# A change to a kernel

A Trainium2 kernel in Tile. Each change is traced through the code before it is run; then its result is given, and at the end why.

## The inputs

From the reference program:

~~~python
kernel_name = 'mk_conv_attn_hybrid_d2_conv_nchw256_a6ef21'
~~~

The reference program's inputs, by name, type and shape:

~~~text
x: float32 [4, 256, 64, 64]
L0_conv_Wq: float32 [256, 256]
L0_conv_bq: float32 [256]
L0_conv_Wk: float32 [256, 256]
L0_conv_bk: float32 [256]
L0_conv_Wv: float32 [256, 256]
L0_conv_bv: float32 [256]
L0_conv_Wo: float32 [256, 256]
L0_conv_bo: float32 [256]
L1_attn_Wp: float32 [128, 256]
L1_attn_bp: float32 [128]
L1_attn_Wg: float32 [1, 128]
L1_ffn_router_w: float32 [8, 256]
L1_ffn_w1: float32 [8, 256, 256]
L1_ffn_b1: float32 [8, 256]
L1_ffn_w2: float32 [8, 256, 256]
L1_ffn_b2: float32 [8, 256]
~~~

## The kernel

This version passes the check below.

~~~python
from contextlib import ExitStack
import concourse.bass as bass
import concourse.tile as tile
from concourse import mybir
from concourse.masks import make_identity
from concourse._compat import with_exitstack
FP = mybir.dt.float32
AF = mybir.ActivationFunctionType
ALU = mybir.AluOpType
AX = mybir.AxisListType
PSUM = bass.MemoryType.PSUM
P = 128
NEG = -1.0e30
def steps(*gens):
    for g in gens:
        yield from g
@with_exitstack
def hybrid_block_kernel(ctx: ExitStack, tc: tile.TileContext, ins: dict, out: bass.AP):
    nc = tc.nc
    x = ins["x"]
    B, C, HW = x.shape
    W = 64
    NC = C // P
    TB = 512
    NT = TB // P
    NBI = HW // TB
    NB = B * NBI
    E = ins["w1b"].shape[0]
    WIN = 64
    GRP = C // 32
    SCALE = float(C) ** -0.5
    XBUFS = 3
    TBUFS = 4
    XW = TB + 2 * W
    AHEAD = NBI
    FETCH = 3
    I32, U32 = mybir.dt.int32, mybir.dt.uint32
    ENG = mybir.EngineType
    GROUPS = (4, 8, 8, 6, 4, 2)
    MOST = max(GROUPS)
    assert sum(GROUPS) == NB
    where = [(k, j) for k, n in enumerate(GROUPS) for j in range(n)]
    slots_of = [2 * n * TB // P + E - 1 for n in GROUPS]
    SLOTS = max(slots_of)
    ROOM = MOST * TB + P
    IN_RANGE = "a slot's expert and row are computed on the chip from counts of a known sum"
    const = ctx.enter_context(tc.tile_pool(name="const", bufs=1))
    xsp = ctx.enter_context(tc.tile_pool(name="xsp", bufs=4))
    xp = ctx.enter_context(tc.tile_pool(name="xp", bufs=XBUFS))
    xtp = ctx.enter_context(tc.tile_pool(name="xtp", bufs=TBUFS))
    vp = ctx.enter_context(tc.tile_pool(name="vp", bufs=3))
    w1p = ctx.enter_context(tc.tile_pool(name="w1p", bufs=1))
    w2p = ctx.enter_context(tc.tile_pool(name="w2p", bufs=2))
    w3p = ctx.enter_context(tc.tile_pool(name="w3p", bufs=3))
    w4p = ctx.enter_context(tc.tile_pool(name="w4p", bufs=4))
    slotp = ctx.enter_context(tc.tile_pool(name="slotp", bufs=3))
    rowp = ctx.enter_context(tc.tile_pool(name="rowp", bufs=FETCH + 1))
    w1sp = ctx.enter_context(tc.tile_pool(name="w1sp", bufs=3))
    hbm = ctx.enter_context(tc.tile_pool(name="hbm", bufs=1, space=bass.MemoryType.DRAM))
    ps_a = ctx.enter_context(tc.tile_pool(name="ps_a", bufs=5, space=PSUM))
    ps_s = ctx.enter_context(tc.tile_pool(name="ps_s", bufs=3, space=PSUM))
    xt, xT = {}, {}
    def load_x(g):
        if g >= NB:
            return
        b, i = divmod(g, NBI)
        t = xp.tile([P, NC, XW], FP, tag="x", name=f"x_{g}")
        lo, hi = max(0, i * TB - W), min(HW, i * TB + TB + W)
        at = lo - (i * TB - W)
        nc.sync.dma_start(
            t[:, :, at : at + hi - lo], x[b, :, lo:hi].rearrange("(c p) n -> p c n", p=P)
        )
        xt[g] = t
    def load_xT(g):
        if g >= NB:
            return
        b, i = divmod(g, NBI)
        t = xtp.tile([P, NT, C], FP, tag="xT", name=f"xT_{g}")
        nc.sync.dma_start(
            t, ins["xT"][b, i * TB : (i + 1) * TB, :].rearrange("(t p) c -> p t c", p=P)
        )
        xT[g] = t
    stats = {}
    def channel_stats(g):
        if g >= NB:
            return
        b, i = divmod(g, NBI)
        pool, tag = (xtp, "xT") if g < NBI and g % 3 else (xsp, "xs")
        t = pool.tile([P, NC, TB], FP, tag=tag, name=f"xs_{g}")
        nc.sync.dma_start(
            t, x[b, :, i * TB : (i + 1) * TB].rearrange("(c p) n -> p c n", p=P)
        )
        if i == 0:
            stats[b] = w2p.tile([P, NC, NBI, 6], FP, tag="stats", name=f"stats_{b}")
        for c in range(NC):
            nc.vector.bn_stats(stats[b][:, c, i, :], t[:, c, :])
    for g in range(NBI):
        channel_stats(g)
    for g in range(XBUFS):
        load_x(g)
    def load_const(name, shape, src):
        t = const.tile(shape, FP, tag=name, name=name)
        nc.scalar.dma_start(t, src)
        return t
    def proj_w(*names):
        t = w2p.tile([P, len(names), NC, C], FP, tag="back", name=names[0])
        for n, name in enumerate(names):
            nc.scalar.dma_start(t[:, n], ins[name].rearrange("(c p) o -> p c o", p=P))
        return (t[:, n] for n in range(len(names)))
    wqT, wkT = proj_w("WqT", "WkT")
    wvT, wo = proj_w("WvT", "Wo")
    bq, bk, bv = (load_const(n, [P, NC], ins[n]) for n in ("bq", "bk", "bv"))
    outb = const.tile([P, C], FP, tag="outb", name="outb")
    nc.scalar.dma_start(outb, ins["bo"].partition_broadcast(P))
    A = ins["WpT"].shape[1]
    wpr = const.tile([P, NC, A + E], FP, tag="wpr", name="wpr")
    nc.scalar.dma_start(wpr[:, :, 0:A], ins["WpT"].rearrange("(c p) a -> p c a", p=P))
    nc.scalar.dma_start(wpr[:, :, A:], ins["rwT"].rearrange("(c p) e -> p c e", p=P))
    bp = load_const("bp", [P, A], ins["bp"].partition_broadcast(P))
    wg = load_const("wg", [P, A], ins["wg"].partition_broadcast(P))
    F1 = NC * C
    w1b = const.tile([P, E, F1 + NC], FP, tag="w1b", name="w1b")
    w2 = const.tile([P, E, NC, C], FP, tag="w2", name="w2")
    b2b = const.tile([P, E, C], FP, tag="b2b", name="b2b")
    def load_experts():
        nc.sync.dma_start(w1b, ins["w1b"].rearrange("e p n -> p e n"))
        for e in range(E):
            nc.sync.dma_start(w2[:, e], ins["w2"][e].rearrange("(c p) f -> p c f", p=P))
        nc.sync.dma_start(b2b, ins["b2"].partition_broadcast(P))
    ident = const.tile([P, P], FP, tag="ident", name="ident")
    make_identity(nc, ident)
    nhalf = const.tile([P, 4], FP, tag="nhalf", name="nhalf")
    nc.gpsimd.memset(nhalf, -0.5)
    gavg = const.tile([P, P], FP, tag="gavg", name="gavg")
    nc.gpsimd.memset(gavg, 1.0 / GRP)
    gview = gavg.rearrange("p (j k) -> p j k", k=GRP)
    nc.gpsimd.affine_select(
        out=gview, in_=gview, compare_op=ALU.is_ge, fill=0.0,
        base=0, pattern=[[-GRP, P // GRP], [0, GRP]], channel_multiplier=1,
    )
    nc.gpsimd.affine_select(
        out=gview, in_=gview, compare_op=ALU.is_ge, fill=0.0,
        base=GRP - 1, pattern=[[GRP, P // GRP], [0, GRP]], channel_multiplier=-1,
    )
    NK = 4 * W
    mask = const.tile([P, NK], FP, tag="mask", name="mask")
    nc.gpsimd.memset(mask, NEG)
    pads = const.tile([P, 3], FP, tag="pads", name="pads")
    nc.gpsimd.memset(pads, NEG)
    for r in range(2):
        part = mask[r * W : (r + 1) * W]
        near = part[:, r * W : (r + 3) * W].rearrange("p (a w) -> p a w", w=W)
        nc.gpsimd.memset(near, 0.0)
        for sign in (1, -1):
            nc.gpsimd.affine_select(
                out=near, in_=near, compare_op=ALU.is_ge, fill=NEG,
                base=1, pattern=[[0, 3], [-sign, W]], channel_multiplier=sign,
            )
        for edge in (0, W - 1):
            nc.gpsimd.affine_select(
                out=pads[r * W : (r + 1) * W], in_=pads[r * W : (r + 1) * W],
                compare_op=ALU.not_equal, fill=0.0,
                base=-edge, pattern=[[0, 3]], channel_multiplier=1,
            )
    logits = []
    for n in range(4):
        t = const.tile([P, NK + 3], FP, tag=f"logits_{n}", name=f"logits_{n}")
        nc.gpsimd.tensor_copy(t[:, NK:], pads)
        logits.append(t)
    band = const.tile([P, P], FP, tag="band", name="band")
    nc.gpsimd.memset(band, 1.0)
    nc.gpsimd.affine_select(
        out=band, in_=band, compare_op=ALU.is_ge, fill=0.0,
        base=0, pattern=[[1, P]], channel_multiplier=-1,
    )
    nc.gpsimd.affine_select(
        out=band, in_=band, compare_op=ALU.is_ge, fill=0.0,
        base=WIN - 1, pattern=[[-1, P]], channel_multiplier=1,
    )
    bandp = const.tile([P, P], FP, tag="bandp", name="bandp")
    nc.gpsimd.memset(bandp, 1.0)
    nc.gpsimd.affine_select(
        out=bandp, in_=bandp, compare_op=ALU.is_ge, fill=0.0,
        base=WIN - 1 - P, pattern=[[-1, P]], channel_multiplier=1,
    )
    before_ = const.tile([P, P], FP, tag="before", name="before")
    nc.gpsimd.memset(before_, 1.0)
    nc.gpsimd.affine_select(
        out=before_, in_=before_, compare_op=ALU.is_gt, fill=0.0,
        base=0, pattern=[[1, P]], channel_multiplier=-1,
    )
    ones = const.tile([P, P], FP, tag="ones", name="ones")
    nc.gpsimd.memset(ones, 1.0)
    zero = const.tile([P, C], FP, tag="zero", name="zero")
    nc.gpsimd.memset(zero, 0.0)
    def iota(name, shape, pattern, base=0, by_partition=0):
        t = const.tile(shape, FP, tag=name, name=name)
        nc.gpsimd.iota(
            t, pattern=pattern, base=base, channel_multiplier=by_partition,
            allow_small_or_imprecise_dtypes=True,
        )
        return t
    favour = iota("favour", [P, NT, E], [[0, NT], [-1, E]], base=E)
    region = iota("region", [P, E], [[ROOM, E]])
    steps_of = iota("steps_of", [P, E, MOST * NT], [[0, E], [P, MOST * NT]])
    upto = const.tile([P, E, E], FP, tag="upto", name="upto")
    nc.gpsimd.memset(upto, 1.0)
    nc.gpsimd.affine_select(
        out=upto, in_=upto, compare_op=ALU.is_ge, fill=0.0,
        base=0, pattern=[[1, E], [-1, E]], channel_multiplier=0,
    )
    slot_no = iota("slot_no", [1, SLOTS], [[1, SLOTS]])
    def rsqrt(out_, var, eps, n, name):
        ve = w4p.tile([P, 4], FP, tag="ve", name=f"ve_{name}")
        nc.vector.tensor_scalar_add(ve[:, :n], var, eps)
        nc.gpsimd.tensor_tensor(out_, ve[:, :n], nhalf[:, :n], ALU.pow)
    qk = const.tile([P, NC, C], FP, tag="qk", name="qk")
    qb = const.tile([P, NC], FP, tag="qb", name="qb")
    vo = const.tile([P, NC, C + 1], FP, tag="vo", name="vo")
    qbk = const.tile([P, 1], FP, tag="qbk", name="qbk")
    bqb = w2p.tile([P, 2, NC, P], FP, tag="xl_tok", name="bqb")
    for ci in range(NC):
        nc.vector.tensor_copy(bqb[:, 0, ci, :], bq[:, ci : ci + 1].to_broadcast([P, P]))
        nc.vector.tensor_copy(bqb[:, 1, ci, :], bv[:, ci : ci + 1].to_broadcast([P, P]))
    def product(dst, pairs, n, name):
        ps = ps_a.tile([P, n], FP, tag="a", name=f"pw_{name}")
        for k, (lhsT, rhs) in enumerate(pairs):
            nc.tensor.matmul(ps, lhsT, rhs, start=(k == 0), stop=(k == NC - 1))
        return ps
    for c in range(NC):
        cols = slice(c * P, (c + 1) * P)
        both = range(NC)
        ps = product(qk, [(wqT[:, o, cols], wkT[:, o, :]) for o in both], C, f"qk{c}")
        nc.vector.tensor_scalar_mul(qk[:, c, :], ps, SCALE)
        ps = product(qb, [(wkT[:, o, cols], bq[:, o : o + 1]) for o in both], 1, f"qb{c}")
        nc.vector.tensor_scalar_mul(qb[:, c : c + 1], ps, SCALE)
        ps = product(vo, [(wvT[:, o, cols], wo[:, o, :]) for o in both], C, f"vo{c}")
        nc.vector.tensor_copy(vo[:, c, 0:C], ps)
        ps = product(vo, [(wqT[:, o, cols], bk[:, o : o + 1]) for o in both], 1, f"u{c}")
        nc.vector.tensor_scalar_mul(vo[:, c, C : C + 1], ps, SCALE)
    ps = product(qbk, [(bqb[:, 0, o, :], bk[:, o : o + 1]) for o in range(NC)], 1, "qbk")
    nc.vector.tensor_scalar_mul(qbk, ps, SCALE)
    ps = product(outb, [(bqb[:, 1, o, :], wo[:, o, :]) for o in range(NC)], C, "outb")
    nc.vector.tensor_add(outb, outb, ps)
    mean_c = const.tile([P, P], FP, tag="mean_c", name="mean_c")
    nc.gpsimd.memset(mean_c, 1.0 / C)
    ps = product(wpr, [(mean_c, wpr[:, ci, :]) for ci in range(NC)], A + E, "wpr")
    for ci in range(NC):
        nc.vector.tensor_sub(wpr[:, ci, :], wpr[:, ci, :], ps)
    norm = {}
    def image_norm(b):
        mv = w2p.tile([P, NC, 2], FP, tag="imv", name=f"imv_{b}")
        for c in range(NC):
            nc.vector.bn_aggr(mv[:, c, :], stats[b][:, c].rearrange("p i s -> p (i s)"))
        mean = w2p.tile([P, NC], FP, tag="imean", name=f"imean_{b}")
        nc.vector.tensor_copy(mean, mv[:, :, 0])
        gm = ps_a.tile([P, NC], FP, tag="a", name=f"gm_{b}")
        nc.tensor.matmul(gm, gavg, mean, start=True, stop=True)
        spread = w2p.tile([P, NC], FP, tag="ispread", name=f"ispread_{b}")
        nc.vector.tensor_sub(spread, mean, gm)
        nc.vector.tensor_mul(spread, spread, spread)
        nc.vector.tensor_add(spread, spread, mv[:, :, 1])
        gv = ps_a.tile([P, NC], FP, tag="a", name=f"gv_{b}")
        nc.tensor.matmul(gv, gavg, spread, start=True, stop=True)
        rg = w2p.tile([P, NC], FP, tag="irg", name=f"irg_{b}")
        rsqrt(rg, gv, 1e-5, NC, f"g{b}")
        vc = w2p.tile([P, NC], FP, tag="ivc", name=f"ivc_{b}")
        nc.vector.tensor_mul(vc, rg, rg)
        nc.vector.tensor_mul(vc, vc, mv[:, :, 1])
        rc = w2p.tile([P, NC], FP, tag="irc", name=f"irc_{b}")
        rsqrt(rc, vc, 1e-5, NC, f"c{b}")
        nc.vector.tensor_mul(rc, rc, rg)
        norm[b] = (mean, rc)
    xn, vt, v0, qt, ct = {}, {}, {}, {}, {}
    def produce(g):
        if g >= NB:
            return
        b, i = divmod(g, NBI)
        if i == 0:
            image_norm(b)
        mean, rc = norm[b]
        t = xn[g] = xt.pop(g)
        lo = W if i == 0 else 0
        hi = XW - W if i == NBI - 1 else XW
        for c in range(NC):
            nc.vector.tensor_scalar(
                t[:, c, lo:hi], t[:, c, lo:hi], mean[:, c : c + 1], rc[:, c : c + 1],
                ALU.subtract, ALU.mult,
            )
        if lo:
            nc.gpsimd.memset(t[:, :, 0:lo], 0.0)
        if hi < XW:
            nc.gpsimd.memset(t[:, :, hi:XW], 0.0)
        yield
        v = vp.tile([P, NT, C + 1], FP, tag="v", name=f"v_{g}")
        vt[g] = v
        if i == 0:
            v0[b] = w1p.tile([P, C + 1], FP, tag="v0", name=f"v0_{b}")
        for j in range(0 if i == 0 else 1, NT + 1):
            ps = ps_a.tile([P, C + 1], FP, tag="a", name=f"psv_{g}_{j}")
            for ci in range(NC):
                nc.tensor.matmul(
                    ps, t[:, ci, j * P : (j + 1) * P], vo[:, ci, :],
                    start=(ci == 0), stop=(ci == NC - 1),
                )
            nc.scalar.copy(v[:, j - 1, :] if j else v0[b], ps)
            if j == 2:
                yield
        yield
        first = v0[b] if i == 0 else vt[g - 1][:, NT - 1, :]
        qdotb = w2p.tile([P, NT], FP, tag="qdotb", name=f"qdotb_{g}")
        ct[g] = qdotb
        H = P // 2
        nc.gpsimd.tensor_scalar(
            qdotb[0:H, 0:1], first[H:P, C : C + 1], qbk[H:P], None, ALU.add
        )
        nc.gpsimd.tensor_scalar(
            qdotb[0:H, 1:NT], v[H:P, 0 : NT - 1, C], qbk[H:P], None, ALU.add
        )
        nc.gpsimd.tensor_scalar(qdotb[H:P, :], v[0:H, :, C], qbk[0:H], None, ALU.add)
        q = w2p.tile([P, NC, TB], FP, tag="q", name=f"q_{g}")
        qt[g] = q
        for co in range(NC):
            ps = ps_a.tile([P, TB], FP, tag="a", name=f"psq_{g}_{co}")
            for ci in range(NC):
                nc.tensor.matmul(
                    ps, qk[:, ci, co * P : (co + 1) * P], t[:, ci, W : W + TB],
                    start=(ci == 0), stop=(ci == NC - 1),
                )
            nc.scalar.activation(q[:, co, :], ps, AF.Identity, bias=qb[:, co : co + 1])
            if co == NC - 1:
                nc.vector.tensor_add(
                    xT[g], xT[g], outb.unsqueeze(1).to_broadcast([P, NT, C])
                )
            yield
    def token_norm(srcs, name):
        mv = w2p.tile([P, NT, 2], FP, tag="tmv", name=f"tmv_{name}")
        for t, src in enumerate(srcs):
            st = w4p.tile([P, 6], FP, tag="tst", name=f"tst_{name}_{t}")
            nc.vector.bn_stats(st, src)
            nc.vector.bn_aggr(mv[:, t, :], st)
        rstd = w2p.tile([P, NT], FP, tag="trstd", name=f"trstd_{name}")
        rsqrt(rstd, mv[:, :, 1], 1e-5, NT, name)
        return mv, rstd
    wxs, sums, table, norm1 = {}, {}, {}, {}
    hots, rowfs, combs, shifts, gathered = {}, {}, {}, {}, {}
    rows_in, rows_out, kept = {}, {}, {}
    chosens, tokens = {}, {}
    latest = []
    def paced(inst):
        if latest:
            tc.add_manual_dep(
                inst.ins, latest[-1].name,
                mybir.DependencyInfo(mybir.DependencyClass.Sync, mybir.DependencyReason.DATA),
                reason="pace of the indirect transfers",
            )
        return inst
    def attend(g):
        if g >= NB:
            return
        b, i = divmod(g, NBI)
        t_, v, q, x1T = xn.pop(g), vt[g], qt.pop(g), xT[g]
        first = v0[b] if i == 0 else vt[g - 1][:, NT - 1, :]
        def softmax(pair):
            top = w4p.tile([P, 2], FP, tag="stop", name=f"stop_{g}_{pair}")
            rows = []
            for u in range(2):
                t = pair + u
                ps = ps_a.tile([P, NK], FP, tag="a", name=f"pss_{g}_{t}")
                for ci in range(NC):
                    nc.tensor.matmul(
                        ps, q[:, ci, t * P : (t + 1) * P], t_[:, ci, t * P : t * P + NK],
                        start=(ci == 0), stop=(ci == NC - 1),
                    )
                s = logits[t]
                nc.vector.tensor_tensor_reduce(
                    out=s[:, 0:NK], in0=ps, in1=mask, scale=1.0, scalar=pads[:, 0:1],
                    op0=ALU.add, op1=ALU.max, accum_out=top[:, u : u + 1],
                )
                rows.append(s)
            qdotb = ct[g][:, pair : pair + 2]
            nc.vector.tensor_add(top, top, qdotb)
            nc.vector.tensor_sub(top, qdotb, top)
            pe = w2p.tile([P, 2, NK + 3], FP, tag="pe", name=f"pe_{g}_{pair}")
            den = w4p.tile([P, 2], FP, tag="den", name=f"den_{g}_{pair}")
            for u in range(2):
                nc.scalar.activation(
                    pe[:, u, :], rows[u], AF.Exp, bias=top[:, u : u + 1],
                    accum_out=den[:, u : u + 1],
                )
            nc.vector.reciprocal(den, den)
            return pe, den
        def apply(pair, pe, den):
            pt = ps_a.tile([P, 2, 2, P], FP, tag="a", name=f"ptp_{g}_{pair}")
            for u in range(2):
                for j in range(2):
                    nc.tensor.transpose(pt[:, u, j, :], pe[:, u, j * P : (j + 1) * P], ident)
            pT = w2p.tile([P, 2, 2, P], FP, tag="pT", name=f"pT_{g}_{pair}")
            latest.append(nc.scalar.copy(pT, pt).ins)
            yield
            ps = ps_a.tile([P, 2, C], FP, tag="a", name=f"psc_{g}_{pair}")
            for u in range(2):
                t = pair + u
                vals = (v[:, t - 1, 0:C] if t else first[:, 0:C], v[:, t, 0:C])
                for j in range(2):
                    nc.tensor.matmul(
                        ps[:, u, :], pT[:, u, j, :], vals[j], start=(j == 0), stop=(j == 1)
                    )
            for u in range(2):
                nc.vector.scalar_tensor_tensor(
                    x1T[:, pair + u, :], ps[:, u, :], den[:, u : u + 1], x1T[:, pair + u, :],
                    ALU.mult, ALU.add,
                )
            yield
        got = [softmax(0)]
        yield
        got.append(softmax(2))
        yield
        yield from apply(0, *got[0])
        yield from apply(2, *got[1])
        load_x(g + XBUFS)
        norm1[g] = token_norm([x1T[:, t, :] for t in range(NT)], f"a{g}")
    def tail(g):
        if not 0 <= g < NB:
            return
        b, i = divmod(g, NBI)
        x1T = xT.pop(g)
        xc = w2p.tile([P, NC, TB], FP, tag="xc", name=f"xc_{g}")
        for c in range(NC):
            pt = ps_a.tile([P, TB], FP, tag="a", name=f"ptx_{g}_{c}")
            for t in range(NT):
                nc.tensor.transpose(
                    pt[:, t * P : (t + 1) * P], x1T[:, t, c * P : (c + 1) * P], ident
                )
            nc.scalar.copy(xc[:, c, :], pt)
        yield
        mv, rstd = norm1.pop(g)
        pj = w2p.tile([P, NT, A], FP, tag="pj", name=f"pj_{g}")
        y8 = w2p.tile([P, NT, E], FP, tag="y8", name=f"y8_{g}")
        for pair in range(0, NT, 2):
            ps = ps_a.tile([P, 2, A + E], FP, tag="a", name=f"psp_{g}_{pair}")
            for u in range(2):
                t = pair + u
                for ci in range(NC):
                    nc.tensor.matmul(
                        ps[:, u, :], xc[:, ci, t * P : (t + 1) * P], wpr[:, ci, :],
                        start=(ci == 0), stop=(ci == NC - 1),
                    )
            for u in range(2):
                t = pair + u
                nc.vector.scalar_tensor_tensor(
                    pj[:, t, :], ps[:, u, 0:A], rstd[:, t : t + 1], bp, ALU.mult, ALU.add
                )
            nc.vector.tensor_copy(y8[:, pair : pair + 2, :], ps[:, :, A:])
            yield
        nc.scalar.activation(pj, pj, AF.Tanh)
        nc.vector.tensor_mul(pj, pj, wg.unsqueeze(1).to_broadcast([P, NT, A]))
        z = w2p.tile([P, NT], FP, tag="z", name=f"z_{g}")
        nc.vector.tensor_reduce(z, pj, AX.X, ALU.add)
        yield
        wx = w2p.tile([P, NT, C + 1 + E], FP, tag="wx", name=f"wx_{g}")
        wxs[g] = wx
        nc.scalar.activation(z, z, AF.Exp, scale=-1.0)
        nc.vector.tensor_scalar_add(z, z, 1.0)
        nc.vector.reciprocal(wx[:, :, C], z)
        gr = w2p.tile([P, NT], FP, tag="gr", name=f"gr_{g}")
        nc.vector.tensor_mul(gr, wx[:, :, C], rstd)
        for t in range(NT):
            nc.vector.tensor_scalar(
                wx[:, t, 0:C], x1T[:, t, :], mv[:, t, 0:1], gr[:, t : t + 1],
                ALU.subtract, ALU.mult,
            )
        nc.vector.tensor_mul(
            wx[:, :, C + 1 :], y8, gr.unsqueeze(2).to_broadcast([P, NT, E])
        )
        yield
        t2 = x1T
        lg = w2p.tile([P, NT, E], FP, tag="lg", name=f"lg_{g}")
        for t in range(NT):
            ps = ps_a.tile([P, C + 1 + E], FP, tag="a", name=f"psw_{g}_{t}")
            before = wx[:, t - 1, :] if t else (wxs[g - 1][:, NT - 1, :] if i else None)
            nc.tensor.matmul(ps, band, wx[:, t, :], start=True, stop=before is None)
            if before is not None:
                nc.tensor.matmul(ps, bandp, before, start=False, stop=True)
            rden = w4p.tile([P, 1], FP, tag="rden", name=f"rden_{g}_{t}")
            nc.vector.reciprocal(rden, ps[:, C : C + 1])
            nc.vector.scalar_tensor_tensor(
                t2[:, t, :], ps[:, 0:C], rden, x1T[:, t, :], ALU.mult, ALU.add
            )
            nc.vector.scalar_tensor_tensor(
                lg[:, t, :], ps[:, C + 1 :], rden, y8[:, t, :], ALU.mult, ALU.add
            )
            if t == 1:
                yield
        mv, rstd = token_norm([t2[:, t, :] for t in range(NT)], f"f{g}")
        tok = w2p.tile([P, NT, C], FP, tag="xl_tok", name=f"tok_{g}")
        for t in range(NT):
            nc.vector.tensor_scalar(
                tok[:, t, :], t2[:, t, :], mv[:, t, 0:1], rstd[:, t : t + 1],
                ALU.subtract, ALU.mult,
            )
        scale = w2p.tile([P, 2, NT], FP, tag="scale", name=f"scale_{g}")
        nc.vector.tensor_scalar_add(scale[:, 0, :], rstd, 1.0)
        nc.vector.scalar_tensor_tensor(
            scale[:, 1, :], mv[:, :, 0], -1.0, rstd, ALU.mult, ALU.mult
        )
        for t in range(NT):
            nc.scalar.activation(
                t2[:, t, :], t2[:, t, :], AF.Identity,
                scale=scale[:, 0, t : t + 1], bias=scale[:, 1, t : t + 1],
            )
        kept[g] = hbm.tile([P, NT, C], FP, tag=f"kept_{g}", name=f"kept_{g}")
        nc.sync.dma_start(kept[g], t2)
        load_xT(g + TBUFS)
        yield
        all_e = [P, NT, E]
        k, j = where[g]
        if j == 0:
            hots[k] = w3p.tile([P, MOST, 2, NT, E], FP, tag="hot", name=f"hot_{k}")
            rowfs[k] = w3p.tile([P, MOST, 2, NT], FP, tag="rowf", name=f"rowf_{k}")
            combs[k] = w3p.tile([P, MOST, 2, NT], FP, tag="comb", name=f"comb_{k}")
        hot, rowf, comb = hots[k][:, j], rowfs[k][:, j], combs[k][:, j]
        best = w2p.tile([P, 2, NT], FP, tag="best", name=f"best_{g}")
        for c in range(2):
            nc.vector.tensor_reduce(best[:, c, :], lg, AX.X, ALU.max)
            at = w2p.tile(all_e, FP, tag="at", name=f"at_{g}_{c}")
            nc.vector.tensor_tensor(
                at, lg, best[:, c, :].unsqueeze(2).to_broadcast(all_e), ALU.is_ge
            )
            nc.vector.tensor_mul(at, at, favour)
            first = w2p.tile([P, NT], FP, tag="first", name=f"first_{g}_{c}")
            nc.vector.tensor_reduce(first, at, AX.X, ALU.max)
            nc.vector.tensor_tensor(
                hot[:, c], at, first.unsqueeze(2).to_broadcast(all_e), ALU.is_equal
            )
            if c == 0:
                nc.vector.scalar_tensor_tensor(lg, hot[:, 0], NEG, lg, ALU.mult, ALU.add)
        diff = w2p.tile([P, NT], FP, tag="diff", name=f"diff_{g}")
        nc.vector.tensor_sub(diff, best[:, 0, :], best[:, 1, :])
        nc.vector.tensor_mul(diff, diff, rstd)
        nc.scalar.activation(diff, diff, AF.Tanh, scale=0.5)
        nc.vector.tensor_scalar(comb[:, 0, :], diff, 0.5, 0.5, ALU.mult, ALU.add)
        nc.vector.tensor_scalar(comb[:, 1, :], diff, -0.5, 0.5, ALU.mult, ALU.add)
        chosen = w2p.tile([P, NT, E], FP, tag="chosen", name=f"chosen_{g}")
        nc.vector.tensor_add(chosen, hot[:, 0], hot[:, 1])
        chosens[g] = chosen
        tokens[g] = tok
        yield
    def ranks(g):
        if not 0 <= g < NB:
            return
        k, j = where[g]
        n_blocks = GROUPS[k]
        hot, rowf = hots[k][:, j], rowfs[k][:, j]
        chosen, tok = chosens.pop(g), tokens.pop(g)
        yield
        yield
        psk = ps_a.tile([P, 2, NT, E], FP, tag="a", name=f"psk2_{g}")
        flat = chosen.rearrange("p t e -> p (t e)")
        nc.tensor.matmul(
            psk[:, 0].rearrange("p t e -> p (t e)"), before_, flat, start=True, stop=True
        )
        nc.tensor.matmul(
            psk[:, 1].rearrange("p t e -> p (t e)"), ones, flat, start=True, stop=True
        )
        so_far = w2p.tile([P, NT + 1, E], FP, tag="so_far", name=f"so_far_{g}")
        nc.vector.tensor_copy(so_far[:, 0, :], region if j == 0 else sums[g - 1][:, NT, :])
        for t in range(NT):
            nc.vector.tensor_add(so_far[:, t + 1, :], so_far[:, t, :], psk[:, 1, t, :])
        sums[g] = so_far
        row = w2p.tile([P, NT, E], FP, tag="row", name=f"row_{g}")
        nc.vector.tensor_add(row, psk[:, 0], so_far[:, 0:NT, :])
        own = w2p.tile([P, 2, NT, E], FP, tag="own", name=f"own_{g}")
        nc.vector.tensor_mul(own, hot, row.unsqueeze(1).to_broadcast([P, 2, NT, E]))
        nc.vector.tensor_reduce(rowf, own, AX.X, ALU.add)
        rows = w2p.tile([P, 2, NT], U32, tag="rows", name=f"rows_{g}")
        nc.vector.tensor_copy(rows, rowf)
        yield
        n_slots = slots_of[k]
        if j == 0:
            for kind, held, n in (("in", rows_in, E * ROOM), ("out", rows_out, n_slots * P)):
                held[k] = hbm.tile(
                    [n, C], FP, tag=f"rows_{kind}_{k}", name=f"rows_{kind}_{k}"
                )
        group = f"dispatch_{k}"
        def scatter(idx, src):
            inst = paced(nc.gpsimd.indirect_dma_start(
                out=rows_in[k], out_offset=bass.IndirectOffsetOnAxis(ap=idx, axis=0),
                in_=src, in_offset=None,
            )).ins
            tc.declare_no_dep(inst, group=group, reason="no two tokens have one row")
            tc.add_to_no_dep_group(group, inst)
        for t in range(NT):
            for c in range(2):
                scatter(rows[:, c, t : t + 1], tok[:, t, :])
            yield
        if j < n_blocks - 1:
            return
        count = w2p.tile([P, E], FP, tag="count", name=f"count_{k}")
        nc.vector.tensor_sub(count, so_far[:, NT, :], region)
        pad = w2p.tile([1, E], I32, tag="pad", name=f"pad_{k}")
        nc.vector.tensor_copy(pad, so_far[0:1, NT, :])
        for e in range(E):
            at = nc.values_load(
                pad[0:1, e : e + 1], engines=[ENG.SP], min_val=0, max_val=E * ROOM - P,
                skip_runtime_bounds_check_because=IN_RANGE,
            )
            inst = nc.sync.dma_start(rows_in[k][bass.ds(at, P), :], zero).ins
            tc.declare_no_dep(inst, group=group, reason="no two tokens have one row")
            tc.add_to_no_dep_group(group, inst)
        yield
        tab_e = [P, E, n_blocks * NT]
        need = w1p.tile([P, E, MOST * NT], FP, tag="need", name=f"need_{k}")[:, :, 0 : n_blocks * NT]
        nc.vector.tensor_tensor(
            need, count.unsqueeze(2).to_broadcast(tab_e), steps_of[:, :, 0 : n_blocks * NT], ALU.is_gt
        )
        slots = w1p.tile([P, E], FP, tag="slots", name=f"slots_{k}")
        nc.vector.tensor_reduce(slots, need, AX.X, ALU.add)
        ends = w1p.tile([P, E, E], FP, tag="ends", name=f"ends_{k}")
        nc.vector.tensor_mul(ends, upto, slots.unsqueeze(1).to_broadcast([P, E, E]))
        end = w1p.tile([P, E], FP, tag="end", name=f"end_{k}")
        nc.vector.tensor_reduce(end, ends, AX.X, ALU.add)
        by_e = [1, n_slots, E]
        past = w1p.tile([1, SLOTS, E], FP, tag="past", name=f"past_{k}")[:, 0:n_slots]
        nc.vector.tensor_tensor(
            past, slot_no[:, 0:n_slots].unsqueeze(2).to_broadcast(by_e),
            end[0:1].unsqueeze(1).to_broadcast(by_e), ALU.is_ge,
        )
        which = w1p.tile([1, SLOTS], FP, tag="which", name=f"which_{k}")[:, 0:n_slots]
        nc.vector.tensor_reduce(which, past, AX.X, ALU.add)
        nc.vector.tensor_mul(past, past, slots[0:1].unsqueeze(1).to_broadcast(by_e))
        first_row = w1p.tile([1, SLOTS], FP, tag="first_row", name=f"first_row_{k}")[:, 0:n_slots]
        nc.vector.tensor_reduce(first_row, past, AX.X, ALU.add)
        nc.vector.tensor_sub(first_row, slot_no[:, 0:n_slots], first_row)
        nc.vector.tensor_scalar_mul(first_row, first_row, float(P))
        nc.vector.scalar_tensor_tensor(
            first_row, which, float(ROOM), first_row, ALU.mult, ALU.add
        )
        nc.vector.scalar_tensor_tensor(
            first_row, which, float(E), first_row, ALU.is_lt, ALU.mult
        )
        nc.vector.tensor_scalar_min(which, which, float(E - 1))
        tab = w2p.tile([1, 2, SLOTS], I32, tag="tab", name=f"tab_{k}")
        nc.vector.tensor_copy(tab[:, 0, 0:n_slots], which)
        nc.vector.tensor_copy(tab[:, 1, 0:n_slots], first_row)
        table[k] = tab
        shift = shifts[k] = w3p.tile([P, E], FP, tag="shift", name=f"shift_{k}")
        nc.vector.tensor_sub(shift, end, slots)
        nc.vector.scalar_tensor_tensor(shift, shift, float(P), region, ALU.mult, ALU.subtract)
        yield
    def experts(k):
        tab = table[k]
        def expert_of(n, engines=(ENG.PE, ENG.DVE)):
            return nc.values_load(
                tab[0:1, 0, n : n + 1], engines=list(engines), min_val=0,
                max_val=E - 1, skip_runtime_bounds_check_because=IN_RANGE,
            )
        def fetch(n):
            at = nc.values_load(
                tab[0:1, 1, n : n + 1], engines=[ENG.SP], min_val=0,
                max_val=E * ROOM - P, skip_runtime_bounds_check_because=IN_RANGE,
            )
            xs = rowp.tile([P, C], FP, tag="xs", name=f"sx_{k}_{n}")
            nc.sync.dma_start(xs, rows_in[k][bass.ds(at, P), :])
            return xs
        def matrix(n):
            e = expert_of(n, [ENG.Pool])
            w1s = w1sp.tile([P, F1 + NC], FP, tag="w1s", name=f"w1s_{k}_{n}")
            nc.gpsimd.tensor_copy(w1s, w1b[:, e, :])
            return w1s
        def pixels(n, xs):
            pt = ps_s.tile([P, NC, P], FP, tag="s", name=f"ptx_{k}_{n}")
            for c in range(NC):
                nc.tensor.transpose(pt[:, c, :], xs[:, c * P : (c + 1) * P], ident)
            xc = w2p.tile([P, NC, P], FP, tag="sxc", name=f"xc_{k}_{n}")
            nc.scalar.copy(xc, pt)
            return xc
        def hidden(n, w1s, xc):
            ps = ps_s.tile([P, NC, P], FP, tag="s", name=f"psh_{k}_{n}")
            for f in range(NC):
                for ci in range(NC):
                    o = ci * C + f * P
                    nc.tensor.matmul(
                        ps[:, f, :], w1s[:, o : o + P], xc[:, ci, :],
                        start=(ci == 0), stop=(ci == NC - 1),
                    )
            h = w2p.tile([P, NC, P], FP, tag="sh", name=f"h_{k}_{n}")
            for f in range(NC):
                inst = nc.scalar.activation(
                    h[:, f, :], ps[:, f, :], AF.Gelu, bias=w1s[:, F1 + f : F1 + f + 1]
                )
            latest.append(inst.ins)
            return h
        def output(n, e, h):
            ps = ps_s.tile([P, C], FP, tag="s", name=f"psy_{k}_{n}")
            for f in range(NC):
                nc.tensor.matmul(
                    ps, h[:, f, :], w2[:, e, f, :], start=(f == 0), stop=(f == NC - 1)
                )
            ys = slotp.tile([P, C], FP, tag="ys", name=f"ys_{k}_{n}")
            nc.vector.tensor_add(ys, ps, b2b[:, e, :])
            nc.sync.dma_start(rows_out[k][n * P : (n + 1) * P, :], ys)
        last = slots_of[k]
        raw = {n: fetch(n) for n in range(FETCH)}
        xcs, hs = {}, {}
        for n in range(-2, last):
            if FETCH <= n + 2 + FETCH < last:
                raw[n + 2 + FETCH] = fetch(n + 2 + FETCH)
            if n + 2 < last:
                xcs[n + 2] = matrix(n + 2), pixels(n + 2, raw.pop(n + 2))
            if 0 <= n + 1 < last:
                hs[n + 1] = expert_of(n + 1), hidden(n + 1, *xcs.pop(n + 1))
            yield
            if n >= 0:
                output(n, *hs.pop(n))
                yield
    def gather(g):
        k, j = where[g]
        every = [P, 2 * NT, E]
        own = w2p.tile(every, FP, tag="own2", name=f"own2_{g}")
        nc.vector.tensor_mul(
            own, hots[k][:, j].rearrange("p c t e -> p (c t) e"),
            shifts[k].unsqueeze(1).to_broadcast(every),
        )
        move = w2p.tile([P, 2 * NT], FP, tag="move", name=f"move_{g}")
        nc.vector.tensor_reduce(move, own, AX.X, ALU.add)
        rows = w2p.tile([P, 2, NT], U32, tag="backs", name=f"backs_{g}")
        nc.vector.tensor_add(
            rows.rearrange("p c t -> p (c t)"), move, rowfs[k][:, j].rearrange("p c t -> p (c t)")
        )
        acc = w2p.tile([P, NT, C], FP, tag="back", name=f"back_{g}")
        nc.sync.dma_start(acc, kept[g])
        halves = []
        for pair in range(0, NT, 2):
            y = xsp.tile([P, 2, 2, C], FP, tag="xs", name=f"yg_{g}_{pair}")
            for u in range(2):
                for c in range(2):
                    t = pair + u
                    paced(nc.gpsimd.indirect_dma_start(
                        out=y[:, u, c, :], out_offset=None, in_=rows_out[k],
                        in_offset=bass.IndirectOffsetOnAxis(ap=rows[:, c, t : t + 1], axis=0),
                    ))
                yield
            halves.append(y)
        gathered[g] = acc, halves
    def combine(g):
        b, i = divmod(g, NBI)
        k, j = where[g]
        comb = combs[k][:, j]
        acc, halves = gathered.pop(g)
        for t in range(NT):
            for c in range(2):
                nc.vector.scalar_tensor_tensor(
                    acc[:, t, :], halves[t // 2][:, t % 2, c, :], comb[:, c, t : t + 1],
                    acc[:, t, :], ALU.mult, ALU.add,
                )
            yield
        nc.sync.dma_start(
            out[b, i * TB : (i + 1) * TB, :].rearrange("(t p) c -> p t c", p=P), acc
        )
    def outputs(k):
        if k < 0:
            return
        at, n = first_of[k], GROUPS[k]
        for g in range(at, at + n + 1):
            both = []
            if g > at:
                both.append(combine(g - 1))
            if g < at + n:
                both.append(gather(g))
            while both:
                for gen in list(both):
                    if next(gen, gens_end) is gens_end:
                        both.remove(gen)
                yield
    gens_end = object()
    first_of = [sum(GROUPS[:k]) for k in range(len(GROUPS))]
    def group(k):
        slots, outs = experts(k), outputs(k - 1)
        n_slots = 2 * slots_of[k]
        n_outs = (NT + 1) * (GROUPS[k - 1] + 1) if k else 0
        due = 0.0
        for _ in slots:
            yield
            due += n_outs / n_slots
            while due >= 1.0:
                due -= 1.0
                next(outs, None)
        for _ in outs:
            yield
    for g in range(TBUFS):
        load_xT(g)
    for _ in produce(0):
        pass
    STEPS, LAG = 26, 0.35
    begins = [at + 2 + LAG for at in first_of[1:]] + [NB + 2.0]
    stream, k, done = iter(()), -1, 0
    def follow(at):
        nonlocal stream, k, done
        while k + 1 < len(GROUPS) and at >= begins[k + 1]:
            for _ in stream:
                pass
            k, done = k + 1, 0
            stream = group(k)
        if k < 0:
            return
        end = begins[k + 1] if k + 1 < len(GROUPS) else at
        due = 2 * slots_of[k] * (at - begins[k]) / max(end - begins[k], 1e-9)
        while done < due:
            done += 1
            next(stream, None)
    for g in range(NB + 2):
        channel_stats(g + AHEAD)
        gens = [attend(g), ranks(g - 2), tail(g - 1), produce(g + 1)]
        if g == 1:
            load_experts()
        n = 0
        while gens:
            for gen in list(gens):
                if next(gen, gens) is gens:
                    gens.remove(gen)
                    continue
                n += 1
                follow(g + min(n / STEPS, 0.999))
    follow(NB + 2.0)
    for _ in stream:
        pass
    for _ in outputs(len(GROUPS) - 1):
        pass
def kernel(**inputs):
    import numpy as np
    import concourse.bacc as bacc
    from concourse.bass_utils import run_bass_kernel_spmd
    def chunks(v):
        return np.moveaxis(v.reshape(*v.shape[:-1], -1, P), -1, 0)
    x = np.asarray(inputs["x"])
    B, C, H, W = x.shape
    conv, attn, ffn = (
        lambda n, k=k: np.asarray(inputs[k + n]) for k in ("L0_conv_", "L1_attn_", "L1_ffn_")
    )
    laid = {
        "x": x.reshape(B, C, H * W),
        "xT": np.moveaxis(x.reshape(B, C, H * W), 1, 2),
        **{n + "T": conv(n).T for n in ("Wq", "Wk", "Wv")},
        "Wo": conv("Wo"),
        **{n: chunks(conv(n)) for n in ("bq", "bk", "bv")},
        "bo": conv("bo"),
        "WpT": attn("Wp").T,
        "bp": attn("bp"),
        "wg": attn("Wg").reshape(-1),
        "rwT": ffn("router_w").T,
        "w1b": np.concatenate(
            [
                np.moveaxis(ffn("w1").reshape(-1, C // P, P, C), 1, 2).reshape(-1, P, C // P * C),
                np.moveaxis(ffn("b1").reshape(-1, C // P, P), 1, 2),
            ],
            axis=2,
        ),
        "w2": ffn("w2"),
        "b2": ffn("b2"),
    }
    nc = bacc.Bacc("TRN2", target_bir_lowering=False, num_devices=1)
    arrays, aps = {}, {}
    for name, a in laid.items():
        a = np.ascontiguousarray(a)
        arrays[f"in_{name}"] = a
        aps[name] = nc.dram_tensor(f"in_{name}", a.shape, FP, kind="ExternalInput").ap()
    out = nc.dram_tensor("out", (B, H * W, C), FP, kind="ExternalOutput").ap()
    with tile.TileContext(nc) as tc:
        hybrid_block_kernel(tc, aps, out)
    r = run_bass_kernel_spmd(nc, [arrays], core_ids=[0])
    return np.moveaxis(r.results[0]["out"].reshape(B, H, W, C), -1, 1)
~~~

## The check

Each version is built for the chip and then run in the instruction-level simulator with its race detector on. The run must end, and the outputs must be finite and agree with the reference within bounds. A version can fail by a data race, a semaphore race, a deadlock, NaN or inf, wrong values, a read of memory that it has not written, or a refusal by the build. The simulator fills memory that was never written with NaN and refuses most reads of bytes that still belong to an earlier tile. Tile gives a tile its slot at its first write; tiles of one tag take their slots in the order in which the code first writes them, while other ready work may be reordered; a deadlock over slots is found when the kernel is built.

## Change 1, to the kernel above

~~~diff
--- before.py
+++ after.py
@@ -586,7 +586,7 @@
         def scatter(idx, src):
             inst = paced(nc.gpsimd.indirect_dma_start(
                 out=rows_in[k], out_offset=bass.IndirectOffsetOnAxis(ap=idx, axis=0),
-                in_=src, in_offset=None,
+                in_=src, in_offset=None, compute_op=ALU.add,
             )).ins
             tc.declare_no_dep(inst, group=group, reason="no two tokens have one row")
             tc.add_to_no_dep_group(group, inst)
~~~

### Trace

1. The diff has one hunk. In `scatter`, inside `ranks(g)`, the call `nc.gpsimd.indirect_dma_start` gains `compute_op=ALU.add`. It touches the DRAM tile `rows_in[k]` (tag `rows_in_{k}`, shape `[E * ROOM, C]`), the index tile `rows`, and the source `tok`. Shapes, tags, pools and waits keep their text.

2. What the operand does. The scatter was a plain copy: row `idx[p]` of `rows_in[k]` receives `tok[p, t, :]`. With an add it becomes a read of the destination row, a sum, and a write back. The Trainium skill's page on DMA says that accumulation during a DMA is tied to SWDGE, issued from GpSimd; this instruction is on `nc.gpsimd`, so engine and operation match. Source and destination are both `FP`, so no cast is involved. Nothing in the printed lines makes the operand illegal.

3. Who writes `rows_in[k]` before the first scatter? The tile is created at `j == 0` by `held[k] = hbm.tile([n, C], FP, tag=f"rows_{kind}_{k}", ...)`. The writers are the scatters and, after the last block of the group, `nc.sync.dma_start(rows_in[k][bass.ds(at, P), :], zero)`. No memset or DMA clears the tile between its creation and the first scatter.

4. First trip by hand: g = 0, k = 0, j = 0. `so_far[:, 0, :]` is `region`, that is 0, ROOM, 2*ROOM and so on, with ROOM = 8 * 512 + 128 = 4224. `row` adds the rank within the chunk, and `rowf` keeps the token's own row for each choice. Token 0's first choice e lands on row e * 4224 when it is that expert's first token. That row has no earlier write. The add reads C = 256 floats from it, which the simulator filled with NaN. NaN plus a finite token is NaN, unless the read itself is refused.

5. Middle trip: g = 4 opens group k = 1 with a fresh tag `rows_in_1`, again unwritten. Each group has its own tag in a pool with `bufs=1`, so no group inherits an earlier group's finished rows. Last trip: g = 31, k = 5, j = 1; its rows start at the `so_far` of block 30, which no earlier scatter named. Ranks are distinct by `before_` and the running sums, so every row is reached by one token once. Every add therefore meets never-written bytes, not an earlier token's.

6. Could the zero write come first and supply the addend? It is issued after the scatter loop of the last block, at `at` loaded from `so_far[0:1, NT, :]`, the row after an expert's last token. It covers rows [end, end + 128), disjoint from every token row in that group. It serves the padding of the last slot, so it closes nothing for the adds.

7. Does the no-dependency group create a race? `tc.declare_no_dep(inst, group=group, ...)` removes ordering among scatters and zero writes. The page on DMA warns that an accumulate beside another access of the same bytes can lose a write. Step 5 gives distinct rows per token and step 6 gives disjoint padding, so no two members touch one byte. Reads of `rows_in[k]` by `fetch` are outside the group, and the changed instruction still names `rows_in[k]` as `out`, so their dependency on the writers remains. Duplicate indices within one DMA are excluded by the same ranks.

8. How does the fault show? `fetch` loads the row into `xs`, `pixels` transposes it through the PE, `hidden` applies the matmul and Gelu, and `output` writes `rows_out`; `combine` adds it to the result. If the accumulating DMA computes with the fill, NaN appears in `rows_in[0]` at the first scatter and travels this path. Alternatively, the check's read of unwritten memory could be flagged. The check describes refusal for bytes that still belong to an earlier tile; never-written memory is said to be filled with NaN. These bytes belong to no earlier tile, since each `rows_in_{k}` tag is used once in DRAM.

9. Weighing. Legality, dtype, ordering and row uniqueness hold from the printed lines. The certain fault on every schedule is the accumulate onto a row that nothing wrote. Its first observable form should be NaN, either at the DMA's result or on the transposed tokens, with a flagged unwritten read as the nearest alternative. The forecast is a failure by NaN.

Verdict before the run: it produces NaN or inf (chance of passing: 3 in 100).

### Result

The version produced NaN or inf.

~~~text
NonfiniteError: rows_in_0_849 has 32768 nan elements, 100%
~~~

## Trying a fix

Steps 3 to 5 found it: `compute_op=ALU.add` reads rows nothing wrote. `rows_in_0` is group 0's tile, and 32768 equals 128 rows times 256 columns, one scatter's size, all NaN. The tile needs zeros before the first scatter, outside the no-dependency group.

~~~diff
--- before.py
+++ after.py
@@ -583,4 +583,9 @@
                     [n, C], FP, tag=f"rows_{kind}_{k}", name=f"rows_{kind}_{k}"
                 )
+        if j == 0:
+            nc.sync.dma_start(
+                rows_in[k].rearrange("(n p) c -> p n c", p=P),
+                zero.unsqueeze(1).to_broadcast([P, E * ROOM // P, C]),
+            )
         group = f"dispatch_{k}"
         def scatter(idx, src):
~~~

ROOM is 4224, or 33 times 128, so the fill covers every row of each group's tile, and a token added to zero keeps its value. The fill is no member of the dispatch group, so scatters and tail zero writes should wait for it. No SBUF or PSUM is added. The remaining risks are a dependency on the fill lost among group members and a race report on the accumulates' reads; the ranks keep their rows distinct. Chance of passing: 77 in 100.

The patched version passed the check.

The run confirms that zeros laid before the scatters remove the NaN, with no race reported; the patched version was not run on a chip. The patch cures the fault and keeps the add. It adds an order: scatters wait for a fill of all `E * ROOM` rows, even in a group of two blocks. The tail writes of `zero` now repeat part of that fill; the run does not test dropping them or a smaller fill.

## Why change 1 failed

The rule comes from the Trainium skill's DMA page, where an accumulating DMA reads its destination and writes it later, together with the check's NaN fill. In the passing kernel the same lines only overwrite, so the unwritten rows are never read by the scatter. On a chip (not run) the sum would take in whatever bytes the HBM rows held, so the values would be harmed wherever those bytes are not zero.

The trace in hindsight. Steps 3 and 4 decided it: no writer precedes the first scatter, and the add reads that row. Step 6 also holds, since an expert receives at most 4096 rows in a group and the zeros fit in the remaining 128. The doubt left open in steps 4 and 8, refusal of the read or NaN, is settled by the message: it reports NaN in group 0's `rows_in` tile itself, not a refused read, and so before the transpose. The message does not say whether the add or a later `fetch` met it, since both have that size. The patched version agrees with steps 2 and 7: with a zero addend the accumulating scatter gave right values and no race was reported.

To carry over. When a copying DMA is changed to accumulate, check that every destination byte it names was written earlier, and that any zero fill relied on for this comes before the add and covers those same rows rather than only the padding.
